# A change to a kernel

A Trainium2 kernel in raw Bass. Each change is traced through the code before it is run; then its result is given, and at the end why.

## The inputs

From the reference program:

~~~python
kernel_name = 'mk_vit_tower_d2_tok_img256_r4_f50cce'
~~~

The reference program's inputs, by name, type and shape:

~~~text
x: float32 [16, 3, 128, 128]
L0_tok_conv_w: float32 [64, 3, 16, 16]
L0_tok_conv_b: float32 [64]
L0_tok_ln_w: float32 [64]
L0_tok_ln_b: float32 [64]
L0_tok_qkv_w: float32 [192, 64]
L0_tok_qkv_b: float32 [192]
L0_tok_proj_w: float32 [64, 64]
L0_tok_proj_b: float32 [64]
L0_tok_ff_w1: float32 [256, 64]
L0_tok_ff_b1: float32 [256]
L0_tok_ff_w2: float32 [64, 256]
L0_tok_ff_b2: float32 [64]
L0_attn_ln_gamma: float32 [64]
L0_attn_ln_beta: float32 [64]
L0_attn_Wq: float32 [64, 64]
L0_attn_bq: float32 [64]
L0_attn_Wk: float32 [64, 64]
L0_attn_bk: float32 [64]
L0_attn_Wv: float32 [64, 64]
L0_attn_bv: float32 [64]
L0_attn_Wpos: float32 [64, 64]
L0_attn_u_bias: float32 [4, 16]
L0_attn_v_bias: float32 [4, 16]
L0_attn_Wout: float32 [64, 64]
L0_attn_bout: float32 [64]
L0_ffn_gate_w: float32 [64, 16]
L0_ffn_gate_b: float32 [16]
L0_ffn_w1: float32 [16, 64, 128]
L0_ffn_b1: float32 [16, 128]
L0_ffn_w2: float32 [16, 128, 64]
L0_ffn_b2: float32 [16, 64]
L0_ffn_gamma: float32 [64]
L0_ffn_beta: float32 [64]
L1_attn_w_qkv: float32 [192, 64]
L1_attn_w_proj: float32 [64, 64]
L1_attn_qn_w: float32 [2]
L1_attn_kn_w: float32 [2]
L1_ffn_ln1_w: float32 [64]
L1_ffn_ln2_w: float32 [64]
L1_ffn_wq: float32 [64, 64]
L1_ffn_wk: float32 [32, 64]
L1_ffn_wv: float32 [32, 64]
L1_ffn_wo: float32 [64, 64]
L1_ffn_router_w: float32 [8, 64]
L1_ffn_w1: float32 [8, 170, 64]
L1_ffn_w2: float32 [8, 64, 170]
L1_ffn_w3: float32 [8, 170, 64]
~~~

## The kernel

This version passes the check below. Parts that the changes do not touch are left out, as marked.

~~~python
from contextlib import ExitStack
import numpy as np
import concourse.bass as bass
from concourse import mybir
F32 = mybir.dt.float32
BF16 = mybir.dt.bfloat16
F32R = mybir.dt.float32r
U16 = mybir.dt.uint16
U32 = mybir.dt.uint32
ALU = mybir.AluOpType
ACT = mybir.ActivationFunctionType
AX = mybir.AxisListType
B, C, IMG, PATCH = 16, 3, 128, 16
D = 64
S = (IMG // PATCH) ** 2
NB = B // 2
NT = NB * S
NQ = NT // 128
KC = C * PATCH * PATCH // 128
FF = 256
E0, F0 = 16, 128
E1, F1 = 8, 170
H1ROWS = E1 * F1
# ... lines 24 to 31 stand in the diff
    "third": [("gate", 2 * E0), ("gate_b", E0), ("iota", E0), ("b2", 128), ("b1", E0), ("gamma", D), ("beta", D),
              ("wqk2", 256), ("wv2", 2 * D), ("wp2", 128), ("maskr", 8), ("maskg", 4), ("cols2", 4),
              ("wq3", 128), ("wqs3", 128), ("wk3", 128), ("wks3", 128), ("wv3", 2 * D), ("wo3", 128),
              ("rope_c", S), ("rope_s", S), ("router", 2 * E1)],
    "half": [("identb", 128), ("causal", 512), ("eye3", 2 * E0), ("sel1", 2 * H1ROWS)],
}
COL0 = ["conv_b", "ln_w", "ln_b", "ff_b1a", "ff_b1b", "ff_b2"]
COL1 = ["bq0", "bk0", "bv0", "bp0", "gamma1", "beta1", "bq1", "bk1", "bv1", "u1", "v1"]
# ... lines 40 to 46 stand in the diff
        sems = {}
        def sem(name):
            if name not in sems:
                sems[name] = ctx.enter_context(nc.semaphore(name))
            return sems[name]
        P = [ctx.enter_context(nc.psum_tensor(f"bank{i}", [128, 512], F32)) for i in range(8)]
        pos_scratch = nc.dram_tensor("pos_scratch", [2, NB // 2, 8, (S + 1) * S], F32, kind="Internal").ap()
        xt = sb("xt", [128, KC, 2 * NT])
        pk = {n: sb(f"pack_{n}", [128, width(n)], U16 if n == "half" else F32) for n in PACKS}
        w = {}
        for n, items in PACKS.items():
            at = 0
            for name, cols in items:
                w[name] = pk[n][:, at:at + cols].bitcast(BF16) if n == "half" else pk[n][:, at:at + cols]
                at += cols
        col = {}
        for base, names in (("cols0", COL0), ("cols1", COL1), ("cols2", COL2)):
            for i, name in enumerate(names):
                col[name] = w[base][:, i:i + 1]
        ident = w["ident"]
# ... lines 67 to 75 left out
            return sb(name, [128, NT])
        conv_t, xn0, h0_t, a0_t, h1_t, h2_t = (big(n) for n in ("conv_t", "xn0", "h0_t", "a0_t", "h1_t", "h2_t"))
        centred, xn = big("centred"), big("xn")
        hid = [sb(f"hid{i}", [128, NT]) for i in range(4)]
        pe_b = sb("pe_b", [128, S])
        stats = sb("stats", [128, 8, 6])
        mv = sb("mv", [128, 8, 2])
# ... lines 83 to 89 stand in the diff
        R = [sb(f"R{i}", [128, 512]) for i in range(2)]
        L = [qv_bd[:, 4 * i:4 * i + 4, :] for i in range(2)]
        cen_s = [sb(f"cen_s{i}", [128, 512]) for i in range(2)]
        prob = [sb(f"prob{i}", [128, 512]) for i in range(2)]
        prob_t = [sb(f"prob_t{i}", [128, 512]) for i in range(2)]
        rowmax = [sb(f"rowmax{i}", [128, 8]) for i in range(2)]
        rowsum = [sb(f"rowsum{i}", [128, 32]) for i in range(2)]
# ... lines 97 to 104 left out
        p_pos = sb("p_pos", [128, 4, S])
        pos_all = sb("pos_all", [128, 4, 8, S + 1])
        shifted_all = sb("shifted_all", [128, 4, 8, S])
# ... lines 108 to 123 left out
        gates3 = sb("gates3", [128, NQ, 128], BF16)
# ... lines 125 to 159 left out
        attn1 = Attn(4, 1.0 / 8.0, V4, w["mask4"],
                     dict(q=4, k_psum=2, k=1, v_psum=1, v=2, keys=4, context=4, context_t=4, context_sb=1), shift=True)
        attn2 = Attn(8, 1.0 / np.sqrt(2.0), V32, w["maskr"],
                     dict(q=2, k=1, v_psum=1, v=4, context=NB, context_t=NB, context_sb=1), units=4 * NB)
        attn3 = Attn(4, 1.0 / 4.0, V4, w["mask4"],
                     dict(q=2, k=1, v_psum=1, v=2, keys=4, context=4, context_t=4, context_sb=1), causal=True)
        N32 = 4 * NB
# ... lines 167 to 173 stand in the diff
                     "egap", "gates", "gates3", "gates_turned", "gates3_turned", "gates_sb",
                     "up0", "gate_b0", "relu0", "hid0", "moe0_out", "z", "z_turned", "h4",
                     "xb_n", "xb_turned", "xb", "qk_psum", "sq", "ms", "root", "qk_n", "qk_turned",
                     "ops2", "ot", "ots", "on", "h5_psum", "h5", "xc_n", "xc_turned", "xc", "x_n",
                     "rope_psum", "rope_q", "x2_psum", "x2", "fin", "f_n", "f_turned", "f",
                     "gate1_psum", "shift1", "exp1", "gates1", "gates31", "gates1_turned", "gates1_sb",
                     "a1", "b1", "g1", "silu1", "hid1", "moe1_out", "o_sb", "o_turned", "out_ready"):
            sem(name)
        for n in range(2):
            for what in ("up", "gelu", "down"):
                sem(f"ffn{n}_{what}")
        s_x = [sem(f"patches{k}") for k in range(KC)]
        s_pos_out = [sem(f"pos_out{i}") for i in range(4)]
        s_pos_in = [sem(f"pos_in{i}") for i in range(4)]
        block = ctx.enter_context(nc.Block())
        @block.sync
        def _(sp):
# ... lines 191 to 196 stand in the diff
            sp.dma_start(w2_sb[:], moe0_w2).then_inc(sems["moe0_down"], 16)
            sp.dma_start(d1_sb[:], moe1_w2).then_inc(sems["moe1_down"], 16)
            sp.wait_ge(sems["conv"], 1)
            for h in range(2):
                sp.dma_start(raw0[64 * h:64 * h + 64, :], moe0_w1).then_inc(sems["moe0"], 16)
            for h in range(2):
                sp.dma_start(raw1[64 * h:64 * h + 64, 0:H1ROWS], moe1_w1).then_inc(sems["moe1"], 16)
                sp.dma_start(raw1[64 * h:64 * h + 64, H1ROWS:2 * H1ROWS], moe1_w3).then_inc(sems["moe1"], 16)
            for u in range(4):
                sp.wait_ge(sems["pos_sb"], u + 1)
                for h in range(2):
                    sp.dma_start(pos_scratch[h, u].rearrange("g (i t) -> i g t", t=S + 1),
                                 pos_sb[u][64 * h:64 * h + 64]).then_inc(s_pos_out[u], 16)
            for u in range(4):
                sp.wait_ge(s_pos_out[u], 32)
                for h in range(2):
                    sp.dma_start(shifted[u][64 * h:64 * h + 64],
                                 pos_scratch[h, u][:, S:].rearrange("g (i t) -> i g t", t=S)
                                 ).then_inc(s_pos_in[u], 16)
            sp.wait_ge(sems["out_ready"], 1)
            sp.dma_start(out, out_n[:]).then_inc(sems["out"], 16)
            sp.wait_ge(sems["out"], 16)
        @block.tensor
        def _(pe):
            mm = nc.tensor.matmul
            def turn(dst, src):
                for q in range(NQ):
                    last = nc.tensor.transpose(dst[:, 128 * q:128 * q + 128], src[:, 128 * q:128 * q + 128], ident)
                return last
            def ffn(n, src):
                banks = [P[i] for i in (2, 3, 4, 5)]
                for f in range(2):
                    for h in range(2):
                        lhs = w["up_lo" if h == 0 else "up_hi"][:, 128 * f:128 * f + 128]
                        mm(banks[2 * f + h][:], lhs, src[:], start=True, stop=True).then_inc(sems[f"ffn{n}_up"], 1)
                for f in range(2):
                    for h in range(2):
                        pe.wait_ge(sems[f"ffn{n}_gelu"], 2 * f + h + 1)
                        last = mm(P[7][64 * h:64 * h + 64, :], w["down"][:, D * f:D * f + D], hid[2 * f + h][:],
                                  start=(f == 0), stop=(f == 1))
                last.then_inc(sems[f"ffn{n}_down"], 1)
            def values(a, src, wv):
                for b in range(NB):
                    for o in range(2):
                        last = mm(P[7][64 * o:64 * o + 64, D * b:D * b + D], src[:, S * b:S * b + S],
                                  wv[:, D * o:D * o + D], start=True, stop=True)
                last.then_inc(a.s("v_psum"), 1)
            def context_t(a, u, images):
                a.wait(pe, "context", u + 1)
                for n, b in enumerate(images):
                    for h in range(2):
                        last = mm(P[6][64 * h:64 * h + 64, S * b:S * b + S], ctx_n[u % 2][:, D * n:D * n + D],
                                  ident[:, 64 * h:64 * h + 64], start=True, stop=True)
                last.then_inc(a.s("context_t"), 1)
            def turn_probs(a, u):
# ... lines 252 to 254 left out
                for x in range(4):
                    last = nc.tensor.transpose(P[2 + u % 2][:, 128 * x:128 * x + 128],
                                               prob[u % 2][:, 128 * x:128 * x + 128], ident)
                last.then_inc(a.s("turned"), 1)
            def attention(a):
                wide = 2 * (a.hd + 1)
                for step in range(a.units + 4):
                    u = step
                    if u < a.units:
# ... lines 264 to 268 left out
                        cols = 512 // a.per
                        for n in range(a.per):
                            if a.causal:
                                mm(P[u % 2][:, cols * n:cols * n + cols], identb, w["causal"][:, 0:cols],
                                   start=True, stop=False)
                            last = mm(P[u % 2][:, cols * n:cols * n + cols], q_bd[:, a.per * u + n, :],
                                      R[u % 2][:, cols * n:cols * n + cols], start=not a.causal, stop=True)
# ... lines 276 to 301 left out
            pe.wait_ge(sems["second"], 16)
            mm(P[6][:, 0:S], w["wpos"][0:64, :], w["pe_s"][0:64, :], start=True, stop=True).then_inc(sems["setup_pos"], 1)
            pe.wait_ge(sems["first"], 16)
            for k in range(KC):
                pe.wait_ge(s_x[k], 16)
                for h in range(2):
                    last = mm(P[0][64 * h:64 * h + 64, :], w["conv_w"][:, D * k:D * k + D],
                              xt[:, k, NT * h:NT * h + NT], start=(k == 0), stop=(k == KC - 1))
            last.then_inc(sems["conv"], 1)
            pe.wait_ge(sems["conv_t"], 1)
            turn(P[1], conv_t).then_inc(sems["conv_n"], 1)
# ... lines 313 to 318 stand in the diff
            mm(P[4][:], w["wq0"], a0_t[:], start=True, stop=True).then_inc(attn0.s("k_psum"), 1)
            mm(P[5][:], w["wk0"], a0_t[:], start=True, stop=True).then_inc(attn0.s("k_psum"), 1)
            values(attn0, a0_t, w["wv0"])
            attention(attn0)
            attn0.wait(pe, "context_sb", 2)
            mm(P[0][:], w["wp0"], ctx_t[:], start=True, stop=True).then_inc(sems["h1_psum"], 1)
            pe.wait_ge(sems["h1"], 1)
            ffn(1, h1_t)
# ... lines 327 to 360 left out
            for q in range(NQ):
                last = nc.tensor.transpose(P[6][0:32, 128 * q:128 * q + 128],
                                           gates[:, 2 * q:2 * q + 2, :].rearrange("p a b -> p (a b)"), ident)
# ... lines 364 to 405 left out
            for o in range(2):
                for q in range(NQ):
                    last = nc.tensor.transpose(P[4 + o][:, 128 * q:128 * q + 128], qk_n[:, q, o, :], ident)
                last.then_inc(sems["qk_turned"], 1)
            a = attn2
            for step in range(N32 + 7):
# ... lines 412 to 437 left out
                if 0 <= u < N32 and u % 4 == 3:
# ... lines 439 to 442 left out
                    for g in range(4):
                        last = nc.tensor.transpose(P[7][:, 128 * g:128 * g + 128],
                                                   out_ts[b % 2][:, 128 * g:128 * g + 128], ident)
# ... lines 446 to 499 left out
            pe.wait_ge(sems["o_sb"], 1)
            turn(P[0], o_t).then_inc(sems["o_turned"], 1)
        @block.scalar
        def _(act):
            ac = nc.scalar.activation
            def gelu(n):
                for i in range(4):
# ... lines 507 to 512 stand in the diff
                   ACT.Copy).then_inc(a.s("v"), 1)
            def attention(a, units):
                for step in range(units + 1):
                    u = step
                    if u < units:
                        a.wait(act, "centred", u + 1)
                        if u >= 2:
                            a.wait(act, "turned", u - 1)
                        ac(prob[u % 2][:], cen_s[u % 2][:], ACT.Exp, scale=a.scale).then_inc(a.s("probs"), 1)
                    u = step - 1
                    if 0 <= u < units:
# ... lines 524 to 526 left out
                        ac(prob_t[u % 2][:], P[2 + u % 2][:], ACT.Copy).then_inc(a.s("probs_t"), 1)
                        if units == N32 and u % 4 == 1 and u > 4:
                            gather(u // 4 - 1)
                if units == N32:
                    gather(NB - 1)
            def gather(b):
                attn2.wait(act, "mixed", 4 * b + 4)
# ... lines 534 to 543 stand in the diff
            ac(k_t[:], P[5][:], ACT.Identity, bias=col["bk0"]).then_inc(attn0.s("k"), 1)
            ac(q_bd[0:64, :, 0:64], heads(P[4][0:64, :], NB), ACT.Identity,
# ... lines 546 to 556 stand in the diff
            attn1.wait(act, "k_psum", 1)
            ac(qv_bd[0:64, :, 0:64], heads(P[4][0:64, :], NB), ACT.Identity,
               bias=bqv[0:64]).then_inc(attn1.s("q"), 1)
            ac(q_bd[0:64, :, 0:64], heads(P[4][0:64, :], NB), ACT.Identity,
               bias=bqu[0:64]).then_inc(attn1.s("q"), 1)
            attn1.wait(act, "k_psum", 2)
            ac(k_t[:], P[5][:], ACT.Identity, bias=col["bk1"]).then_inc(attn1.s("k"), 1)
            even_values(attn1)
            for u in range(4):
# ... lines 566 to 574 stand in the diff
            ac(egap[:], gap[:], ACT.Exp).then_inc(sems["egap"], 1)
            act.wait_ge(sems["gates_turned"], 1)
            ac(gates_t[:], P[6][0:32, :], ACT.Copy).then_inc(sems["gates_sb"], 1)
            UB = [P[0], P[1], P[5], P[6]]
            for i in range(2 * E0):
                act.wait_ge(sems["up0"], i + 1)
                if i >= 2:
# ... lines 582 to 587 stand in the diff
            for n in range(2):
                act.wait_ge(sems["qk_psum"], n + 1)
                ac(sq[:, 512 * n:512 * n + 512], P[2 + n][:], ACT.Square).then_inc(sems["sq"], 1)
            attn2.wait(act, "v_psum", 1)
            v_in = P[7][:].rearrange("p (b h g d) -> p b h g d", b=NB, h=2, d=2)
            v_out = V32.rearrange("p (b g) c -> p b g c", b=NB)
            for h in range(2):
# ... lines 595 to 618 stand in the diff
                if i >= 2:
                    act.wait_ge(sems["hid1"], i - 1)
                ac(relu_h[i % 2][0:rows, :], P[i % 2][0:rows, :], ACT.Silu).then_inc(sems["silu1"], 1)
            act.wait_ge(sems["moe1_out"], 1)
            ac(o_t[:], P[4][:], ACT.Copy).then_inc(sems["o_sb"], 1)
        @block.vector
        def _(dve):
            v = nc.vector
            steps = [0]
            def link(ins):
                steps[0] += 1
                ins.then_inc(sems["dve_step"], 1)
                dve.wait_ge(sems["dve_step"], steps[0])
            def link_all(ins):
                steps[0] += 1
                ins.then_inc(sems["dve_step"], 1)
            def moments(src):
                for g in range(8):
                    link_all(v.bn_stats(stats[:, g, :], src[:, D * g:D * g + D]))
                dve.wait_ge(sems["dve_step"], steps[0])
# ... lines 639 to 648 stand in the diff
                return v.tensor_tensor(heads(dst, 8), heads(centred[:], 8), over(r, D), ALU.mult)
            EPS = 1e-5
            def double_norm(src, dst, done, eps2):
                moments(src)
# ... lines 653 to 659 stand in the diff
                v.tensor_copy(a.V[64:128, :, a.hd + 1:2 * a.hd + 1],
                              P[7][64:128, :].rearrange("p (a b) -> p a b", b=a.hd)).then_inc(a.s("v"), 1)
            def centre_scores(a, u):
                a.wait(dve, "scores", u + 1)
                if u >= 2:
                    a.wait(dve, "probs", u - 1)
                src = P[u % 2][:]
                if a.shift:
                    dve.wait_ge(s_pos_in[u], 32)
                    src = cen_s[u % 2][:]
                    link(v.tensor_tensor(src, P[u % 2][:], shifted[u].rearrange("p g t -> p (g t)"), ALU.add))
                link(v.tensor_reduce(rowmax[u % 2][:], heads(src, 8), AX.X, ALU.max))
                v.tensor_tensor(heads(cen_s[u % 2][:], 8), heads(src, 8), over(rowmax[u % 2][:], S),
                                ALU.subtract).then_inc(a.s("centred"), 1)
            def normalise(a, u):
# ... lines 675 to 678 left out
                link(v.reciprocal(rowsum[u % 2][:, 0:8], o[:, :, a.hd]))
# ... lines 680 to 687 left out
            def one_hots(n, done):
# ... lines 689 to 691 left out
                dve.wait_ge(sems["dve_step"], steps[0])
                for k in range(2):
                    link_all(v.tensor_tensor(hot[k][:, :, 0:n], hot[k][:, :, 0:n], over(w12[:, :, k], n), ALU.mult))
                dve.wait_ge(sems["dve_step"], steps[0])
# ... lines 696 to 698 left out
            def split3(n, done):
# ... lines 700 to 703 left out
                link(v.tensor_copy(part(0), g))
                link(v.tensor_tensor(r, g, part(0), ALU.subtract))
                link(v.tensor_copy(part(1), r))
                v.tensor_tensor(part(2), r, part(1), ALU.subtract).then_inc(sems[done], 1)
            def split_x(src, ready, done):
# ... lines 709 to 712 left out
                dve.wait_ge(sems["dve_step"], steps[0])
                for h in range(2):
                    p, other = slice(64 * h, 64 * h + 64), slice(64 - 64 * h, 128 - 64 * h)
                    v.tensor_tensor(x_split[h][other, :], src[p, :], x_split[h][p, :].bitcast(F32),
                                    ALU.subtract).then_inc(sems[done], 1)
            dve.wait_ge(sems["second"], 16)
            dve.wait_ge(sems["setup_pos"], 1)
            v.tensor_tensor(p_pos[:], each(P[6][:, 0:S], 4), over(w["mask4"], S), ALU.mult).then_inc(sems["p_pos"], 1)
            dve.wait_ge(sems["conv_n"], 1)
# ... lines 722 to 728 stand in the diff
            v.scalar_tensor_tensor(out=heads(h0_t[:], NB), in0=heads(P[2][:], NB), scalar=col["ln_w"],
                                   in1=each(pe_b[:], NB), op0=ALU.mult, op1=ALU.add).then_inc(sems["h0"], 1)
            dve.wait_ge(sems["ffn0_down"], 1)
            v.tensor_scalar(a0_t[:], P[7][:], col["ff_b2"], None, ALU.add).then_inc(attn0.s("context_sb"), 1)
            dve.wait_ge(sems["zeros"], 5)
            attn0.wait(dve, "k_psum", 1)
            v.tensor_scalar(q_bd[64:128, :, 64:128], heads(P[4][64:128, :], NB), col["bq0"][64:128], None,
# ... lines 736 to 752 left out
                            ALU.add).then_inc(attn1.s("q"), 1)
            odd_values(attn1)
            attention(attn1)
            dve.wait_ge(sems["h3_psum"], 1)
            dve.wait_ge(sems["h2_nb"], 1)
            v.tensor_tensor(h3_n[:], P[0][:], h2_nb[:], ALU.add).then_inc(sems["h3"], 1)
            dve.wait_ge(sems["h3"], 1)
# ... lines 760 to 766 stand in the diff
            dve.wait_ge(sems["gate_psum"], 1)
            link(v.tensor_tensor(logit[:], P[7][:, 0:8 * E0].rearrange("p (g e) -> p g e", g=8),
                                 each(w["gate_b"], 8), ALU.add))
            for g in range(8):
                link_all(v.max(top8[:, g, :], logit[:, g, :]))
            dve.wait_ge(sems["dve_step"], steps[0])
            for g in range(8):
                link_all(v.max_index(top8i[:, g, :], top8[:, g, :], logit[:, g, :]))
            v.tensor_tensor(gap[:], top8[:, :, 1], top8[:, :, 0], ALU.subtract).then_inc(sems["gap"], 1)
            dve.wait_ge(sems["dve_step"], steps[0])
            link(v.tensor_copy(topf[:], top8i[:]))
            dve.wait_ge(sems["egap"], 1)
            link(v.tensor_scalar(wsum[:], egap[:], 1.0, None, ALU.add))
            link(v.reciprocal(w12[:, :, 0], wsum[:]))
            link(v.tensor_tensor(w12[:, :, 1], w12[:, :, 0], egap[:], ALU.mult))
            one_hots(E0, "gates")
            dve.wait_ge(sems["zeros"], 5)
            split3(E0, "gates3")
            dve.wait_ge(sems["gates3_turned"], 1)
            v.tensor_copy(gates_t3[:], P[5][:].bitcast(BF16)[:, 0:NT]).then_inc(sems["gates_sb"], 1)
            for i in range(2 * E0):
                dve.wait_ge(sems["relu0"], i + 1)
                dve.wait_ge(sems["gate_b0"], i + 1)
                v.tensor_tensor(gated[i % 4][:], P[2 + i % 2][:], relu_h[i % 2][:], ALU.mult).then_inc(sems["hid0"], 1)
            dve.wait_ge(sems["moe0_out"], 1)
            v.tensor_tensor(z_t[:], P[4][:], y_t[:], ALU.add).then_inc(sems["z"], 1)
            dve.wait_ge(sems["z_turned"], 1)
# ... lines 794 to 800 stand in the diff
            v.tensor_tensor(h4_n[:], centred[:], h3_nb[:], ALU.add).then_inc(sems["h4"], 1)
            dve.wait_ge(sems["h4"], 1)
# ... lines 803 to 809 stand in the diff
                pair = sq[:, 512 * n:512 * n + 512].rearrange("p (a d) -> p a d", d=2)
                link(v.tensor_tensor(qk_ms[:, 256 * n:256 * n + 256], pair[:, :, 0], pair[:, :, 1], ALU.add))
                v.tensor_scalar(qk_ms[:, 256 * n:256 * n + 256], qk_ms[:, 256 * n:256 * n + 256], 0.5, 1e-6,
                                ALU.mult, ALU.add).then_inc(sems["ms"], 1)
            attn2.wait(dve, "v_psum", 1)
            v_in = P[7][:].rearrange("p (b h g d) -> p b h g d", b=NB, h=2, d=2)
            v_out = V32.rearrange("p (b g) c -> p b g c", b=NB)
            for h in range(2):
                v.tensor_copy(v_out[64:128, :, :, 6 * h + 3:6 * h + 5], v_in[64:128, :, h]).then_inc(attn2.s("v"), 1)
            dve.wait_ge(sems["root"], 1)
            link(v.reciprocal(qk_ms, qk_r))
# ... lines 821 to 827 left out
            def normalise32(b):
# ... lines 829 to 834 left out
                for h in range(2):
                    p = slice(64 * h, 64 * h + 64)
                    of = o[p, :, 6 * h:6 * h + 6].rearrange("p a (o d) -> p a o d", o=2)
                    link_all(v.reciprocal(rs[p], of[:, :, :, 2]))
                dve.wait_ge(sems["dve_step"], steps[0])
# ... lines 840 to 851 left out
                if 0 <= u < N32 and u % 4 == 3:
                    normalise32(u // 4)
            dve.wait_ge(sems["h5_psum"], 1)
            v.tensor_tensor(h5_n[:], P[0][:], h4_n[:], ALU.add).then_inc(sems["h5"], 1)
            dve.wait_ge(sems["h5"], 1)
            moments(h5_n)
            link(v.tensor_scalar(rin[:, 8:16], mv[:, :, 1], EPS, None, ALU.add))
# ... lines 859 to 865 stand in the diff
                dve.wait_ge(sems["rope_psum"], i + 1)
                link_all(v.tensor_tensor(heads(rope[i], NB), heads(P[bank][:], NB),
                                         each(w["rope_c" if i % 2 == 0 else "rope_s"], NB), ALU.mult))
                if i == 1:
                    dve.wait_ge(sems["dve_step"], steps[0])
                    for h in range(2):
                        p = slice(64 * h, 64 * h + 64)
                        v.tensor_tensor(q_bd[p, :, 64 * h:64 * h + 64], heads(rope[0][p, :], NB),
                                        heads(rope[1][p, :], NB), ALU.add).then_inc(attn3.s("q"), 1)
            dve.wait_ge(sems["dve_step"], steps[0])
            v.tensor_tensor(k_t[:], rope[2], rope[3], ALU.add).then_inc(attn3.s("k"), 1)
            odd_values(attn3)
            attention(attn3)
            dve.wait_ge(sems["x2_psum"], 1)
            dve.wait_ge(sems["x_n"], 1)
            v.tensor_tensor(x2_n[:], P[0][:], x_n[:], ALU.add).then_inc(sems["x2"], 1)
# ... lines 882 to 891 stand in the diff
            lg = P[7][:, 0:8 * E1].rearrange("p (g e) -> p g e", g=8)
            link(v.tensor_reduce(gap[:], lg, AX.X, ALU.max))
            v.tensor_tensor(logit[:, :, 0:E1], lg, over(gap[:], E1), ALU.subtract).then_inc(sems["shift1"], 1)
            dve.wait_ge(sems["exp1"], 1)
            link(v.tensor_reduce(wsum[:], resid[:, :, 0:E1], AX.X, ALU.add))
            link(v.reciprocal(gap[:], wsum[:]))
            link(v.tensor_tensor(logit[:, :, 0:E1], resid[:, :, 0:E1], over(gap[:], E1), ALU.mult))
            for g in range(8):
                link_all(v.max(top8[:, g, :], logit[:, g, 0:E1]))
            dve.wait_ge(sems["dve_step"], steps[0])
            for g in range(8):
                link_all(v.max_index(top8i[:, g, :], top8[:, g, :], logit[:, g, 0:E1]))
            link_all(v.tensor_tensor(wsum[:], top8[:, :, 0], top8[:, :, 1], ALU.add))
            dve.wait_ge(sems["dve_step"], steps[0])
            link_all(v.tensor_copy(topf[:], top8i[:]))
            link(v.tensor_scalar(wsum[:], wsum[:], 1e-9, None, ALU.add))
# ... lines 908 to 914 stand in the diff
            for i in range(2 * T1):
                rows = min(128, H1ROWS - 128 * (i // 2))
                dve.wait_ge(sems["silu1"], i + 1)
                dve.wait_ge(sems["b1"], i + 1)
                link(v.tensor_tensor(relu_h[i % 2][0:rows, :], P[2 + i % 2][0:rows, :], relu_h[i % 2][0:rows, :],
                                     ALU.mult))
                dve.wait_ge(sems["g1"], i + 1)
                v.tensor_tensor(gated[i % 4][0:rows, :], P[5 + i % 2][0:rows, :], relu_h[i % 2][0:rows, :],
                                ALU.mult).then_inc(sems["hid1"], 1)
            dve.wait_ge(sems["o_turned"], 1)
            dve.wait_ge(sems["fin"], 1)
            v.tensor_tensor(out_n[:], P[0][:], fin_n[:], ALU.add).then_inc(sems["out_ready"], 1)
# ... lines 927 to 938 stand in the diff
                    if u == 0:
                        a.wait(pool, "k", 1)
                    if u >= 2:
                        a.wait(pool, "scores", u - 1)
                    for n in range(a.per):
                        b = a.per * u + n
                        ins = g.tensor_tensor(
                            R[u % 2][:, 512 // a.per * n:512 // a.per * (n + 1)].rearrange("p (h j) -> p h j", j=S),
                            each(k_t[:, S * b:S * b + S], a.H), over(a.mask, S), ALU.mult)
                    ins.then_inc(a.s("keys"), 1)
            def split_weights(raw, split, loaded, n, done):
                pool.wait_ge(sems[loaded], n)
                for h in range(2):
                    p = slice(64 * h, 64 * h + 64)
                    g.tensor_copy(split[h][p, :], raw[p, :]).then_inc(sems[done], 1)
                pool.wait_ge(sems[done], 2)
                for h in range(2):
                    p = slice(64 * h, 64 * h + 64)
# ... lines 957 to 963 stand in the diff
            pool.wait_ge(sems["zeros"], 3)
            g.memset(V0[0:64, :, 8:9], 1.0).then_inc(sems["zeros"], 1)
            g.memset(V0[64:128, :, 17:18], 1.0).then_inc(sems["zeros"], 1)
# ... lines 967 to 974 stand in the diff
            pool.wait_ge(sems["ones"], 5)
            g.memset(V4[0:64, :, 16:17], 1.0).then_inc(sems["ones"], 1)
            g.memset(V4[64:128, :, 33:34], 1.0).then_inc(sems["ones"], 1)
            pool.wait_ge(sems["ones"], 7)
            keys(attn0)
            attn0.wait(pool, "keys", attn0.units)
            split_weights(raw0, w1_split, "moe0", 32, "w1_split")
# ... lines 982 to 994 stand in the diff
            g.memset(V32, 0.0).then_inc(sems["moe_zeros"], 1)
            pool.wait_ge(sems["moe_zeros"], 2)
            for h in range(2):
# ... lines 998 to 1005 stand in the diff
                if b >= 2:
                    attn2.wait(pool, "scores", 4 * (b - 1))
                g.tensor_tensor(heads(R[b % 2][:], 8), each(k_t[:, S * b:S * b + S], 8), over(w["maskr"], S),
# ... lines 1009 to 1020 stand in the diff
    out[:k, :n] = a
    out[k:, n:] = a
    return out
def rows128(a):
    out = np.zeros((128, a.shape[1]), a.dtype)
    out[:a.shape[0]] = a
    return out
# ... lines 1028 to 1037 left out
def lay_out(a):
# ... lines 1039 to 1041 left out
    patches = np.ascontiguousarray(x.transpose(1, 3, 5, 0, 2, 4)).reshape(KC, 128, 2 * NT)
    i, pos = angles(D, S)
    div = np.exp(-np.log(f(10000.0)) * i / f(D)).astype(f)
    pe = np.zeros((S, D), f)
    pe[:, 0::2], pe[:, 1::2] = np.sin(pos * div), np.cos(pos * div)
    div1 = np.exp(i * f(-np.log(10000.0) / D)).astype(f)
    pe1 = np.zeros((S, D), f)
# ... lines 1049 to 1052 left out
    def column(*cols):
        return np.stack([twice(x.reshape(-1, 1))[:, 0] if x.size == D else x.reshape(-1) for x in cols], axis=1)
    def pad(m, n):
        return np.concatenate([m, np.zeros((128, n - m.shape[1]), m.dtype)], axis=1)
    qkv = a["L0_tok_qkv_w"].T
    qkv_b = a["L0_tok_qkv_b"]
    ffup = a["L0_tok_ff_w1"].T
    zero = np.zeros((D, FF), f)
    ffb = a["L0_tok_ff_b1"]
    qn, kn = (np.tile(a[f"L1_attn_{n}n_w"], D // 2) for n in "qk")
    first = {
        "conv_w": a["L0_tok_conv_w"].reshape(D, KC, 128).transpose(2, 1, 0).reshape(128, KC * D),
        "ident": np.eye(128, dtype=f),
# ... lines 1066 to 1071 stand in the diff
    second = {
        "wq0": block_diagonal(qkv[:, :D]), "wk0": block_diagonal(qkv[:, D:2 * D]),
        "wv0": value_weights(qkv[:, 2 * D:], 8), "wp0": block_diagonal(a["L0_tok_proj_w"].T),
        "cols1": pad(column(qkv_b[:D], qkv_b[D:2 * D], qkv_b[2 * D:], a["L0_tok_proj_b"], a["L0_attn_ln_gamma"],
                            a["L0_attn_ln_beta"], a["L0_attn_bq"], a["L0_attn_bk"], a["L0_attn_bv"],
                            a["L0_attn_u_bias"].reshape(-1), a["L0_attn_v_bias"].reshape(-1)), 16),
        "mask8": mask(8, c // 8), "mask4": mask(4, c // 16),
# ... lines 1079 to 1088 left out
    fr = np.outer(np.arange(S, dtype=f), inv)
# ... lines 1090 to 1093 left out
    third = {
# ... lines 1095 to 1108 left out
    key = np.arange(512) % S
    query = np.arange(128) % S
    sel1 = np.zeros((128, 2, H1ROWS), f)
    eye3 = np.zeros((128, 2 * E0), f)
# ... lines 1113 to 1119 left out
    def packed(name, parts):
        got = [parts[n] for n, _ in PACKS[name]]
        assert [g.shape[1] for g in got] == [n for _, n in PACKS[name]], name
        return np.ascontiguousarray(np.concatenate(got, axis=1))
    def hidden(wt):
        return np.ascontiguousarray(wt.reshape(H1ROWS, D).T)
    w2 = np.zeros((T1 * 128, D), f)
# ... lines 1127 to 1133 stand in the diff
        "moe1_w1": hidden(a["L1_ffn_w1"]), "moe1_w3": hidden(a["L1_ffn_w3"]),
        "moe1_w2": np.ascontiguousarray(w2.reshape(T1, 128, D).transpose(1, 0, 2)).reshape(128, T1 * D),
    }
def kernel(**inputs):
    import concourse.bacc as bacc
    from concourse.bass_utils import run_bass_kernel_spmd
    arrays = lay_out(inputs)
# ... lines 1141 to 1144 left out
    tower_program(nc, **args, out=out)
    r = run_bass_kernel_spmd(nc, [{f"in_{n}": x for n, x in arrays.items()}], core_ids=[0])
    got = r.results[0]["out_tokens"]
    return np.ascontiguousarray(got.reshape(2, S, NQ, 2, D).transpose(3, 2, 0, 1, 4)).reshape(B, S, D)
~~~

## The check

Each version is built for the chip and then run in the instruction-level simulator with its race detector on. The run must end, and the outputs must be finite and agree with the reference within bounds. A version can fail by a data race, a semaphore race, a deadlock, NaN or inf, wrong values, a read of memory that it has not written, or a refusal by the build. The simulator fills memory that was never written with NaN and refuses most reads of bytes that still belong to an earlier tile.

## Change 1, to the kernel above

~~~diff
--- before.py
+++ after.py
@@ -24,8 +24,8 @@
 T1 = -(-H1ROWS // 128)
 NEG = -1e30
 PACKS = {
-    "first": [("conv_w", KC * D), ("ident", 128), ("cols0", 8), ("pe_t", S), ("up_lo", FF), ("up_hi", FF),
-              ("down", 2 * D)],
+    "first": [("conv_w", KC * D), ("ident", 128), ("cols0", 8), ("pe_t", S)],
+    "ffn": [("up_lo", FF), ("up_hi", FF), ("down", 2 * D)],
     "second": [("wq0", 128), ("wk0", 128), ("wv0", 2 * D), ("wp0", 128), ("cols1", 16), ("mask8", 8),
                ("mask4", 4), ("wpos", 128), ("pe_s", S), ("wq1", 128), ("wk1", 128), ("wv1", 2 * D),
                ("wo1", 128), ("bout", D)],
@@ -40,7 +40,7 @@
 COL2 = ["qn", "kn", "ln1", "ln2"]
 def width(pack):
     return sum(n for _, n in PACKS[pack])
-def tower_program(nc, patches, first, second, third, half_consts, moe0_w1, moe0_w2, moe1_w1, moe1_w3, moe1_w2, out):
+def tower_program(nc, patches, first, ffn_w, second, third, half_consts, moe0_w1, moe0_w2, moe1_w1, moe1_w3, moe1_w2, out):
     with ExitStack() as ctx:
         def sb(name, shape, dt=F32):
             return ctx.enter_context(nc.sbuf_tensor(name, shape, dt))
@@ -83,7 +83,9 @@
         rin = sb("rin", [128, 16])
         rout = sb("rout", [128, 16])
         msq = sb("msq", [128, 8])
-        minus_half = sb("minus_half", [128, 16])
+        root_sb = sb("root_sb", [128, 16])
+        one = sb("one", [128, 1])
+        scrap = sb("scrap", [128, 24])
         q_bd = sb("q_bd", [128, NB, 128])
         qv_bd = sb("qv_bd", [128, NB, 128])
         k_t = big("k_t")
@@ -167,7 +169,7 @@
         for name in ("conv", "conv_t", "conv_n", "n0", "xn0_turned", "h0", "pe_b", "setup_pos", "p_pos", "bias1",
                      "zeros", "ones", "moe_zeros", "w1_split", "u_split", "moe0_down", "moe1_down", "x0_high", "x0_split", "x1_high",
                      "x1_split", "half_m",
-                     "dve_step", "act_step", "pool_step", "rin", "rout", "first", "second", "third", "halfw",
+                     "dve_step", "act_step", "pool_step", "rin", "rout", "one", "first", "ffn_w", "second", "third", "halfw",
                      "moe0", "moe1", "out",
                      "h1_psum", "h1", "h2", "h2_turned", "h2_n", "h2_nb", "xa_n", "xa_turned", "xa",
                      "pos_psum", "pos_sb", "h3_psum", "h3", "h3_nb", "y_n", "y_turned", "y", "gate_psum", "gap",
@@ -191,6 +193,7 @@
             sp.dma_start(pk["first"][:], first).then_inc(sems["first"], 16)
             for k in range(KC):
                 sp.dma_start(xt[:, k, :], patches[k]).then_inc(s_x[k], 16)
+            sp.dma_start(pk["ffn"][:], ffn_w).then_inc(sems["ffn_w"], 16)
             sp.dma_start(pk["second"][:], second).then_inc(sems["second"], 16)
             sp.dma_start(pk["third"][:], third).then_inc(sems["third"], 16)
             sp.dma_start(pk["half"][:], half_consts).then_inc(sems["halfw"], 16)
@@ -313,6 +316,7 @@
             pe.wait_ge(sems["n0"], 1)
             turn(P[2], xn0).then_inc(sems["xn0_turned"], 1)
             pe.wait_ge(sems["h0"], 1)
+            pe.wait_ge(sems["ffn_w"], 16)
             ffn(0, h0_t)
             pe.wait_ge(sems["ffn0_down"], 1)
             attn0.wait(pe, "context_sb", 1)
@@ -507,6 +511,16 @@
                     act.wait_ge(sems[f"ffn{n}_up"], i + 1)
                     ac(hid[i][:], P[2 + i][:], ACT.Gelu_apprx_tanh,
                        bias=col["ff_b1a" if i < 2 else "ff_b1b"]).then_inc(sems[f"ffn{n}_gelu"], 1)
+            roots, loads = [0], [0]
+            def load_table(function):
+                loads[0] += 1
+                ac(scrap[:, loads[0]:loads[0] + 1], one[:], function)
+            def root(cols=8, then=None):
+                roots[0] += 1
+                act.wait_ge(sems["rin"], roots[0])
+                ac(root_sb[:, 0:cols], rin[:, 0:cols], ACT.Sqrt).then_inc(sems["rout"], 1)
+                if then is not None:
+                    load_table(then)
             def even_values(a):
                 a.wait(act, "v_psum", 1)
                 ac(a.V[0:64, :, 0:a.hd], P[7][0:64, :].rearrange("p (a b) -> p a b", b=a.hd),
@@ -534,10 +548,14 @@
                 if b >= 2:
                     act.wait_ge(sems["on"], b - 1)
                 ac(out_ts[b % 2][:], P[4 + b % 2][:], ACT.Copy).then_inc(sems["ots"], 1)
+            act.wait_ge(sems["one"], 1)
+            load_table(ACT.Sqrt)
             act.wait_ge(sems["first"], 16)
             act.wait_ge(sems["conv"], 1)
             ac(conv_t[:], P[0][:], ACT.Identity, bias=col["conv_b"]).then_inc(sems["conv_t"], 1)
+            root(then=ACT.Gelu_apprx_tanh)
             gelu(0)
+            load_table(ACT.Exp)
             act.wait_ge(sems["second"], 16)
             act.wait_ge(sems["zeros"], 5)
             attn0.wait(act, "k_psum", 2)
@@ -546,11 +564,14 @@
                bias=col["bq0"][0:64]).then_inc(attn0.s("q"), 1)
             even_values(attn0)
             attention(attn0, attn0.units)
+            load_table(ACT.Gelu_apprx_tanh)
             attn0.wait(act, "context_t", attn0.units)
             ac(ctx_t[:], P[6][:], ACT.Identity, bias=col["bv0"]).then_inc(attn0.s("context_sb"), 1)
             gelu(1)
+            load_table(ACT.Sqrt)
             act.wait_ge(sems["h2_turned"], 1)
             ac(h2_n[:], P[0][:], ACT.Copy).then_inc(sems["h2_n"], 1)
+            root(then=ACT.Exp)
             act.wait_ge(sems["xa_turned"], 1)
             ac(xa_t[:], P[1][:], ACT.Identity, bias=col["beta1"], scale=col["gamma1"]).then_inc(sems["xa"], 1)
             act.wait_ge(sems["bias1"], 2)
@@ -566,9 +587,11 @@
                 act.wait_ge(sems["pos_psum"], u + 1)
                 ac(pos_sb[u][:, :, 1:S + 1], heads(P[2 + u % 2][:], 8), ACT.Copy).then_inc(sems["pos_sb"], 1)
             attention(attn1, attn1.units)
+            load_table(ACT.Sqrt)
             attn1.wait(act, "context_t", attn1.units)
             ac(ctx_t[:], P[6][:], ACT.Identity, bias=col["bv1"]).then_inc(attn1.s("context_sb"), 1)
             act.wait_ge(sems["third"], 16)
+            root(then=ACT.Exp)
             act.wait_ge(sems["y_turned"], 1)
             ac(y_t[:], P[1][:], ACT.Copy).then_inc(sems["y"], 1)
             act.wait_ge(sems["gap"], 1)
@@ -582,6 +605,9 @@
                     act.wait_ge(sems["hid0"], i - 1)
                 ac(relu_h[i % 2][:], UB[i % 4][:], ACT.Relu,
                    bias=w["b1"][:, i // 2:i // 2 + 1]).then_inc(sems["relu0"], 1)
+            load_table(ACT.Sqrt)
+            root()
+            root()
             act.wait_ge(sems["moe_zeros"], 6)
             act.wait_ge(sems["xb_turned"], 1)
             ac(xb_t[:], P[1][:], ACT.Copy).then_inc(sems["xb"], 1)
@@ -595,24 +621,30 @@
                 ac(v_out[0:64, :, :, 6 * h:6 * h + 2], v_in[0:64, :, h], ACT.Copy).then_inc(attn2.s("v"), 1)
             act.wait_ge(sems["ms"], 2)
             ac(qk_r, qk_ms, ACT.Sqrt).then_inc(sems["root"], 1)
+            load_table(ACT.Exp)
             act.wait_ge(sems["qk_turned"], 1)
             ac(q_bd[0:64, :, 0:64], heads(P[4][0:64, :], NB), ACT.Copy,
                scale=col["qn"][0:64]).then_inc(attn2.s("q"), 1)
             act.wait_ge(sems["qk_turned"], 2)
             ac(k_t[:], P[5][:], ACT.Copy, scale=col["kn"]).then_inc(attn2.s("k"), 1)
             attention(attn2, N32)
+            load_table(ACT.Sqrt)
             attn2.wait(act, "context_t", NB)
             ac(ctx_t[:], P[6][:], ACT.Copy).then_inc(attn2.s("context_sb"), 1)
+            root(16, then=ACT.Exp)
             act.wait_ge(sems["xc_turned"], 1)
             ac(xc_t[:], P[1][:], ACT.Copy, scale=col["ln1"]).then_inc(sems["xc"], 1)
             even_values(attn3)
             attention(attn3, attn3.units)
+            load_table(ACT.Sqrt)
             attn3.wait(act, "context_t", attn3.units)
             ac(ctx_t[:], P[6][:], ACT.Copy).then_inc(attn3.s("context_sb"), 1)
+            root(then=ACT.Exp)
             act.wait_ge(sems["f_turned"], 1)
             ac(f_t[:], P[1][:], ACT.Copy, scale=col["ln2"]).then_inc(sems["f"], 1)
             act.wait_ge(sems["shift1"], 1)
             ac(resid[:, :, 0:E1], logit[:, :, 0:E1], ACT.Exp).then_inc(sems["exp1"], 1)
+            load_table(ACT.Silu)
             for i in range(2 * T1):
                 rows = min(128, H1ROWS - 128 * (i // 2))
                 act.wait_ge(sems["a1"], i + 1)
@@ -639,10 +671,11 @@
                 for g in range(8):
                     link_all(v.bn_aggr(mv[:, g, :], stats[:, g, :]))
                 dve.wait_ge(sems["dve_step"], steps[0])
-            powers = [0]
-            def root(n):
-                powers[0] += 1
-                dve.wait_ge(sems["rout"], powers[0])
+            roots = [0]
+            def root(cols=8):
+                roots[0] += 1
+                dve.wait_ge(sems["rout"], roots[0])
+                link(v.reciprocal(rout[:, 0:cols], root_sb[:, 0:cols]))
             def centre(src):
                 link(v.tensor_tensor(heads(centred[:], 8), heads(src, 8), over(mv[:, :, 0], D), ALU.subtract))
             def scaled(dst, r):
@@ -653,7 +686,7 @@
                 v.tensor_scalar(rin[:, 0:8], mv[:, :, 1], 1.0 + eps2, EPS * eps2, ALU.mult,
                                 ALU.add).then_inc(sems["rin"], 1)
                 centre(src)
-                root(1)
+                root()
                 scaled(dst, rout[:, 0:8]).then_inc(done, 1)
             def odd_values(a):
                 a.wait(dve, "v_psum", 1)
@@ -722,7 +755,7 @@
             moments(P[1])
             v.tensor_scalar(rin[:, 0:8], mv[:, :, 1], EPS, None, ALU.add).then_inc(sems["rin"], 1)
             centre(P[1][:])
-            root(1)
+            root()
             scaled(xn0[:], rout[:, 0:8]).then_inc(sems["n0"], 1)
             dve.wait_ge(sems["xn0_turned"], 1)
             dve.wait_ge(sems["pe_b"], 1)
@@ -760,7 +793,7 @@
             moments(h3_n)
             v.tensor_scalar(rin[:, 0:8], mv[:, :, 1], EPS, None, ALU.add).then_inc(sems["rin"], 1)
             centre(h3_n[:])
-            root(1)
+            root()
             scaled(y_n[:], rout[:, 0:8]).then_inc(sems["y_n"], 1)
             split_x(y_t, "y", "x0_split")
             dve.wait_ge(sems["third"], 16)
@@ -794,7 +827,7 @@
             moments(P[0])
             v.tensor_scalar(rin[:, 0:8], mv[:, :, 1], EPS, None, ALU.add).then_inc(sems["rin"], 1)
             centre(P[0][:])
-            root(1)
+            root()
             link(scaled(xn[:], rout[:, 0:8]))
             link(v.tensor_tensor(heads(centred[:], 8), heads(xn[:], 8), each(w["gamma"], 8), ALU.mult))
             dve.wait_ge(sems["h3_nb"], 1)
@@ -803,7 +836,7 @@
             moments(h4_n)
             v.tensor_scalar(rin[:, 0:8], mv[:, :, 1], EPS, None, ALU.add).then_inc(sems["rin"], 1)
             centre(h4_n[:])
-            root(1)
+            root()
             scaled(xn[:], rout[:, 0:8]).then_inc(sems["xb_n"], 1)
             for n in range(2):
                 dve.wait_ge(sems["sq"], n + 1)
@@ -859,7 +892,7 @@
             v.tensor_scalar(rin[:, 0:8], mv[:, :, 1], 1.0 + 1e-6, EPS * 1e-6, ALU.mult,
                             ALU.add).then_inc(sems["rin"], 1)
             centre(h5_n[:])
-            root(1)
+            root(16)
             scaled(xn[:], rout[:, 0:8]).then_inc(sems["xc_n"], 1)
             scaled(x_n[:], rout[:, 8:16]).then_inc(sems["x_n"], 1)
             for i, bank in enumerate((4, 5, 2, 3)):
@@ -882,10 +915,9 @@
             dve.wait_ge(sems["x2"], 1)
             moments(x2_n)
             link(v.tensor_tensor(msq[:], mv[:, :, 0], mv[:, :, 0], ALU.mult))
-            link(v.scalar_tensor_tensor(out=rin[:, 0:8], in0=mv[:, :, 1], scalar=1e-6, in1=msq[:], op0=ALU.add,
-                                        op1=ALU.add))
-            v.tensor_copy(rin[:, 8:16], rin[:, 0:8]).then_inc(sems["rin"], 1)
-            root(1)
+            v.scalar_tensor_tensor(out=rin[:, 0:8], in0=mv[:, :, 1], scalar=1e-6, in1=msq[:], op0=ALU.add,
+                                   op1=ALU.add).then_inc(sems["rin"], 1)
+            root()
             v.tensor_tensor(heads(xn[:], 8), heads(x2_n[:], 8), over(rout[:, 0:8], D), ALU.mult).then_inc(sems["f_n"], 1)
             split_x(f_t, "f", "x1_split")
             dve.wait_ge(sems["gate1_psum"], 1)
@@ -908,7 +940,7 @@
             link(v.reciprocal(gap[:], wsum[:]))
             link(v.tensor_tensor(w12[:], top8[:, :, 0:2], over(gap[:], 2), ALU.mult))
             one_hots(E1, "gates1")
-            dve.wait_ge(sems["half_m"], 2)
+            dve.wait_ge(sems["half_m"], 1)
             split3(E1, "gates31")
             dve.wait_ge(sems["gates1_turned"], 1)
             v.tensor_copy(gates_t3[:], P[7][:].bitcast(BF16)[:, 0:NT]).then_inc(sems["gates1_sb"], 1)
@@ -927,12 +959,6 @@
         @block.gpsimd
         def _(pool):
             g = nc.gpsimd
-            n_pow = [0]
-            def power(cols):
-                n_pow[0] += 1
-                pool.wait_ge(sems["rin"], n_pow[0])
-                g.tensor_tensor(rout[:, 0:cols], rin[:, 0:cols], minus_half[:, 0:cols],
-                                ALU.pow).then_inc(sems["rout"], 1)
             def keys(a):
                 cols = S * a.per
                 for u in range(a.units):
@@ -957,7 +983,7 @@
                     g.tensor_tensor(split[1 - h][p, :], raw[p, :], split[h][p, :].bitcast(F32),
                                     ALU.subtract).then_inc(sems[done], 1)
                 pool.wait_ge(sems[done], 4)
-            g.memset(minus_half[:], -0.5).then_inc(sems["half_m"], 1)
+            g.memset(one[:], 1.0).then_inc(sems["one"], 1)
             g.memset(q_bd[:], 0.0).then_inc(sems["zeros"], 1)
             g.memset(V0[:], 0.0).then_inc(sems["zeros"], 1)
             g.memset(qv_bd[:], 0.0).then_inc(sems["zeros"], 1)
@@ -967,8 +993,6 @@
             pool.wait_ge(sems["zeros"], 5)
             pool.wait_ge(sems["first"], 16)
             g.tensor_scalar(pe_b[:], w["pe_t"], col["ln_b"], None, ALU.add).then_inc(sems["pe_b"], 1)
-            pool.wait_ge(sems["half_m"], 1)
-            power(8)
             g.memset(V4[:], 0.0).then_inc(sems["ones"], 1)
             for i in range(4):
                 g.memset(pos_sb[i], 0.0).then_inc(sems["ones"], 1)
@@ -982,13 +1006,12 @@
             pool.wait_ge(sems["second"], 16)
             g.tensor_tensor(bqv[:], col["bq1"], col["v1"], ALU.add).then_inc(sems["bias1"], 1)
             g.tensor_tensor(bqu[:], col["bq1"], col["u1"], ALU.add).then_inc(sems["bias1"], 1)
-            power(8)
             pool.wait_ge(sems["h2_n"], 1)
             g.tensor_tensor(heads(h2_nb[:], 8), heads(h2_n[:], 8), each(w["bout"], 8), ALU.add).then_inc(sems["h2_nb"], 1)
             keys(attn1)
             g.memset(gates3[:], 0.0).then_inc(sems["moe_zeros"], 1)
-            power(8)
             pool.wait_ge(sems["third"], 16)
+            pool.wait_ge(sems["h3"], 1)
             g.tensor_tensor(heads(h3_nb[:], 8), heads(h3_n[:], 8), each(w["beta"], 8), ALU.add).then_inc(sems["h3_nb"], 1)
             pool.wait_ge(sems["h3_nb"], 1)
             split_weights(raw1, u_split, "moe1", 64, "u_split")
@@ -998,8 +1021,6 @@
                 g.memset(V32[0:64, :, 6 * h + 2:6 * h + 3], 1.0).then_inc(sems["moe_zeros"], 1)
                 g.memset(V32[64:128, :, 6 * h + 5:6 * h + 6], 1.0).then_inc(sems["moe_zeros"], 1)
             pool.wait_ge(sems["moe_zeros"], 6)
-            power(8)
-            power(8)
             attn2.wait(pool, "k", 1)
             attn2.wait(pool, "q", 2)
             for b in range(NB):
@@ -1009,12 +1030,10 @@
                                 ALU.mult).then_inc(sems["ops2"], 1)
                 g.tensor_tensor(L[b % 2], each(q_bd[:, b, :], 4), over(w["maskg"], 128),
                                 ALU.mult).then_inc(sems["ops2"], 1)
-            power(16)
             keys(attn3)
             pool.wait_ge(sems["x2"], 1)
             g.tensor_tensor(fin_n[:], x2_n[:], h5_n[:], ALU.add).then_inc(sems["fin"], 1)
             g.memset(gates3[:], 0.0).then_inc(sems["half_m"], 1)
-            power(16)
 def block_diagonal(a):
     k, n = a.shape
     out = np.zeros((2 * k, 2 * n), a.dtype)
@@ -1066,6 +1085,8 @@
         "cols0": pad(column(a["L0_tok_conv_b"], a["L0_tok_ln_w"], a["L0_tok_ln_b"], ffb[:128], ffb[128:],
                             a["L0_tok_ff_b2"]), 8),
         "pe_t": twice(pe.T),
+    }
+    ffn_w = {
         "up_lo": np.concatenate([ffup, zero]), "up_hi": np.concatenate([zero, ffup]),
         "down": a["L0_tok_ff_w2"].T.reshape(2, 128, D).transpose(1, 0, 2).reshape(128, 2 * D),
     }
@@ -1127,7 +1148,7 @@
     w2[:H1ROWS] = a["L1_ffn_w2"].transpose(0, 2, 1).reshape(H1ROWS, D)
     return {
         "patches": patches,
-        "first": packed("first", first), "second": packed("second", second), "third": packed("third", third),
+        "first": packed("first", first), "ffn_w": packed("ffn", ffn_w), "second": packed("second", second), "third": packed("third", third),
         "half_consts": np.ascontiguousarray(packed("half", half).view(np.uint16)[:, 1::2]),
         "moe0_w1": np.ascontiguousarray(a["L0_ffn_w1"].transpose(1, 0, 2)).reshape(D, E0 * F0),
         "moe0_w2": np.ascontiguousarray(a["L0_ffn_w2"].transpose(1, 0, 2)).reshape(F0, E0 * D),
~~~

### Trace

1. Hunks in order.
 - PACKS: `up_lo`, `up_hi`, `down` move from "first" to a new pack "ffn" (640 columns); the signature gains `ffn_w`.
 - SBUF: `minus_half` goes; `root_sb` [128,16], `one` [128,1] and `scrap` [128,24] arrive.
 - Semaphores "one" and "ffn_w" are added.
 - SP: one more DMA into `pk["ffn"]`. PE: a wait on `ffn_w` before `ffn(0, h0_t)`.
 - ACT: helpers `load_table` and `root`, with calls throughout.
 - DVE: `root(cols)` now takes a reciprocal of `root_sb` into `rout`; the last norm writes only `rin[:, 0:8]`; the `half_m` wait drops from 2 to 1.
 - Pool: `power` and its seven calls go; `one` is memset; a wait on `h3` is added.
 - Host: dictionaries are split to match.

2. Who fills the ffn weights? `sp.dma_start(pk["ffn"][:], ffn_w).then_inc(sems["ffn_w"], 16)` is the one DMA on that semaphore, and PE has `pe.wait_ge(sems["ffn_w"], 16)` before the first matmul that reads `w["up_lo"]`. `down` and the second `ffn(1, h1_t)` come later on the same PE queue. The host's `packed("ffn", ffn_w)` asserts widths 256, 256, 128: `concatenate([ffup, zero])` is [128,256], `down` is reshaped to (128, 2*D). The returned key `ffn_w` matches the parameter; the argument-building lines 1141 to 1144 are left out. `cols0`, `pe_t`, `ident` and `conv_w` stay in "first", where the existing waits cover them.

3. Does `scrap` have enough columns? Calls of `load_table`: opening Sqrt 1; root 1 then Gelu 2; Exp 3; Gelu 4; Sqrt 5; root 2 then Exp 6; Sqrt 7; root 3 then Exp 8; Sqrt 9; after qk_r Exp 10; Sqrt 11; root 6 then Exp 12; Sqrt 13; root 7 then Exp 14; Silu 15. The highest slice is `scrap[:, 15:16]` of 24. No column is written twice and none is read. The input `one[:]` is written by `g.memset(one[:], 1.0).then_inc(sems["one"], 1)`, and ACT begins with `act.wait_ge(sems["one"], 1)`. Both operands are SBUF fp32 [128,1], legal for ScalarE.

4. Do the root counts agree? DVE increments `rin` for xn0 (1), the double norm (2), h3_n (3), P[0] after z_turned (4), h4_n (5), h5_n (6), x2_n (7). ACT has `root` after conv_t, after h2_n, after the `third` wait, twice after the relu0 loop, `root(16, ...)`, and the last one: seven. The sixth is 16 wide on both sides, the others 8. Each ACT call increments `rout` by 1, and Pool's increments are gone, so one engine owns it.

5. Can ACT now block itself, since it waits for `rin` inside its queue?
 - Root 1: DVE needs `conv_n`, which follows from `conv_t`, issued just before. Closed.
 - Root 2: ACT has copied `h2_n` before waiting; `xa_turned` and the bias work come after. Nothing later on ACT is shown feeding rin 2.
 - Root 3: h3 needs `h3_psum` (through `context_sb`, already issued) and `h2_nb`, which Pool makes after `h2_n`. Closed.
 - Roots 4 and 5: rin 4 needs `moe0_out`, whose last relu is issued before. rin 5 needs h4, hence `h3_nb` from Pool, which waits only for `third`, `h3` and its earlier work. DVE obtains rout 4 before it produces rin 5; ACT serves them in that order.
 - Root 6: h5 follows attn2's `context_sb`, issued before. Root 7: x2 follows attn3's `context_sb` and `x_n`. No cycle.

6. Are `rin`, `root_sb` and `rout` safely reused? Trip 1: DVE writes `rin[:, 0:8]`, ACT waits rin ≥ 1, writes `root_sb[:, 0:8]`, DVE waits rout ≥ 1, then `link(v.reciprocal(rout..., root_sb...))` waits for its own completion. The link answers the Vector engine's stale read hazard, which the Trainium skill's page "VectorE: DVE Perf Modes" describes, before `scaled` reads `rout`. Trip 2 writes `rin` only after rout 1, and ACT overwrites `root_sb` only after rin 2, later than the linked reciprocal. Trip 6: `rin[:, 8:16]` is written through a link and 0:8 carries the increment, so all 16 columns are there; `rout[:, 8:16]` feeds `x_n`. Trip 7 writes and reads 8 columns; `msq` is linked before `scalar_tensor_tensor`. An earlier `scaled` reading `rout` is separated from the next reciprocal by the linked operations in `moments`.

7. Are the numbers the same? Before, rin to the power -0.5; now 1/Sqrt(rin). The inputs are variance plus a positive constant, so no zero. The Trainium skill's page "ScalarE: Activation LUTs" gives sqrt a measured error of at most 58 ULP over [1,2) and recommends Sqrt with VectorE's reciprocal. The size is about 1e-5 relative, yet router choices could flip only on near ties. No structural change of value.

8. What did each removed `power` wait protect on Pool?
 - First: V4 and pos_sb memsets can now start before rin 1. Is either memory in use by conv? `V4[:]` is used like the tensor `V0[:]`, and `pos_all` is declared on its own; the aliasing lines are left out, and nothing printed overlaps them with `xt`.
 - Second: `h2_n` is still waited for before `h2_nb`.
 - Third: it had stood in for h3_n being complete. `pool.wait_ge(sems["h3"], 1)` replaces it, and h3 is the increment of the instruction that writes `h3_n`. Later V32 memset is thereby still behind attention 1.
 - Fourth and fifth: `attn2.wait(pool, "k", 1)` and `"q", 2` follow, covering `k_t` and `q_bd`.
 - Sixth: `keys(attn3)` has its own `a.wait(pool, "k", 1)`, which is behind attn2's readers of R.
 - Seventh: it was the last instruction.

9. `half_m`: the minus_half increment is gone, leaving the final `gates3` memset as the single increment; the wait of 1 therefore means that memset, and `split3(E1, ...)` writes gates3 after it. With 2 it would have hung; the change lowers it.

10. Space: 41 floats added, 16 removed, 100 bytes per partition; the packs only split. Sqrt, Exp, Gelu and Silu are four large functions' sets, below eight.

11. Weighing: no fault followed to a failure. The riskiest new access is Pool's read of `h3_n` without the rin wait, closed by `pool.wait_ge(sems["h3"], 1)`. Remaining doubt is unseen aliasing of V4 or pos_sb, and precision at the routers. The forecast is a pass.

Verdict before the run: it passes the check (chance of passing: 86 in 100).

### Result

The version failed with a data race.

~~~text
RaceCondition: Single-core race (core 0)
WRITE(gates3) without proper synchronization with prior op WRITE(gates3) which is Pool instruction #43, but this WRITE is only synchronized with Pool instructions through #42.
Prior Instruction I-3277 :  PL Memset out=[dt.bfloat16@gates3_set:[[512, 128], [1, 512]]] mode=Const constant=0  update:S[moe_zeros]++1
Current Instruction I-2516 : DVE TensorCopy wait:S[zeros]>=5 out=[dt.bfloat16@gates3_set:[[512, 128], [128, 4], [1, 32]]] in=[dt.float32@gates_set:[[128, 128], [1, 128]]]  update:S[dve_step]++1
~~~

## Trying a fix

The message says that DVE instruction I-2516, a TensorCopy into gates3 waiting for zeros >= 5, is ordered only behind Pool instructions through #42, while Memset I-3277 of gates3, which raises moe_zeros, is #43. The copy is `link(v.tensor_copy(part(0), g))` in `split3(E0, "gates3")`. The five zeros increments precede that memset. Formerly Pool's third `power(8)` followed it, and DVE's third wait on rout ordered the memset as well. The change deleted that call and moved rout to ACT, whose increment carries no such order. DVE can wait for the memset itself: its moe_zeros increment is Pool's first. V32's later increments follow Pool's wait on h3_nb, so they cannot meet the count of 1 in its place. The second `split3` waits for half_m, and V32's DVE writes follow sq, issued after ACT waits moe_zeros >= 6.

~~~diff
--- before.py
+++ after.py
@@ -815,4 +815,5 @@
             one_hots(E0, "gates")
             dve.wait_ge(sems["zeros"], 5)
+            dve.wait_ge(sems["moe_zeros"], 1)
             split3(E0, "gates3")
             dve.wait_ge(sems["gates3_turned"], 1)
~~~

The added wait places all gates3 writes of the first split behind the memset. It cannot block: Pool issues that memset after `keys(attn1)`, before waiting for third or h3, and DVE is already beyond attention 1. No increment is added, so no count shifts. The remaining risk is another order that a removed `power` carried, through left-out aliases or lines after this point, such as raw1 and V32; the printed paths there look covered. Chance of passing: 85 in 100.

The patched version passed the check.

The run confirms that waiting for `moe_zeros` >= 1 closes the race, and no second fault showed; the patched version was not run on a chip. The patch cures the fault: it restores the lost order and leaves Sqrt on ScalarE. No other printed place needs mending; the forecast's doubt about left-out aliases gave no failure in this run.

## Why change 1 failed

What decides the case is that a wait orders only the work behind the increments it counts. The Trainium skill's architecture page agrees: engines run in parallel and synchronize only through semaphores, and unsynced access to the same memory is a real hazard. Before the change, the edge from Pool to VectorE through `rout` protected these lines. The added `h3` wait runs the other way, and VectorE's `h3_nb` wait comes only after `split3`.

On a chip a late memset could zero the split gates. Its long head start makes that improbable; not run.

The trace in hindsight. Step 8 went wrong. For the third `power` it wrote "it had stood in for h3_n being complete" and then followed only the `h3` wait that replaced it and the later V32 memset. It treated each removed call only as a wait by Pool, and never as an increment that told VectorE how far Pool had come. The memset of `gates3` stands directly above the removed line in the printed diff.

Step 4 noted "Pool's increments are gone, so one engine owns it" without asking what those increments had ordered. Step 9 checked the second `gates3` memset against `half_m` and did not look at the first against `moe_zeros`. Step 11 then rested on the `h3` wait, which orders the opposite direction. The counts of 15 `scrap` columns (step 3), seven roots (step 4) and 100 bytes (step 10) hold. The patched version passed with no other edit.

To carry over. When work moves off an engine along with its semaphore increments, list every earlier read and write on that engine that the waiters learned of through those increments, and check that each is still ordered by some other path before the next access that conflicts with it; where none is, add a wait.
